# A change to a kernel

A Trainium2 kernel in raw Bass. Each change is traced through the code before it is run; then its result is given, and at the end why.

## The inputs

From the reference program:

~~~python
kernel_name = 'mk_metaformer_d4_conv_nchw384_r4_38385e'
~~~

The reference program's inputs, by name, type and shape:

~~~text
x: float32 [16, 96, 16, 16]
L0_conv_w_large: float32 [96, 1, 13, 13]
L0_conv_w_small: float32 [96, 1, 3, 3]
L0_conv_g_l: float32 [96]
L0_conv_b_l: float32 [96]
L0_conv_m_l: float32 [96]
L0_conv_v_l: float32 [96]
L0_conv_g_s: float32 [96]
L0_conv_b_s: float32 [96]
L0_conv_m_s: float32 [96]
L0_conv_v_s: float32 [96]
L0_conv_g_i: float32 [96]
L0_conv_b_i: float32 [96]
L0_conv_m_i: float32 [96]
L0_conv_v_i: float32 [96]
L0_ffn_gate_w: float32 [96, 4]
L0_ffn_gate_b: float32 [4]
L0_ffn_w1: float32 [4, 96, 384]
L0_ffn_b1: float32 [4, 384]
L0_ffn_w2: float32 [4, 384, 96]
L0_ffn_b2: float32 [4, 96]
L1_conv_Wq: float32 [96, 24]
L1_conv_q_scale: float32 [96]
L1_conv_q_bias: float32 [96]
L1_conv_Wk: float32 [96, 96]
L1_conv_k_scale: float32 [96]
L1_conv_k_bias: float32 [96]
L1_conv_Wv: float32 [192, 96]
L1_conv_v_scale: float32 [192]
L1_conv_v_bias: float32 [192]
L1_conv_Wp: float32 [24, 192]
L1_conv_p_scale: float32 [24]
L1_conv_p_bias: float32 [24]
L1_conv_Wo: float32 [96, 24]
L1_conv_o_scale: float32 [96]
L1_conv_o_bias: float32 [96]
L1_ffn_gate_w: float32 [96, 4]
L1_ffn_gate_b: float32 [4]
L1_ffn_w1: float32 [4, 96, 384]
L1_ffn_b1: float32 [4, 384]
L1_ffn_w2: float32 [4, 384, 96]
L1_ffn_b2: float32 [4, 96]
L2_conv_w_v: float32 [96, 1, 3, 3]
L2_conv_b_v: float32 [96]
L2_conv_w_q: float32 [96, 1, 3, 3]
L2_conv_b_q: float32 [96]
L2_conv_w_k: float32 [96, 1, 3, 3]
L2_conv_b_k: float32 [96]
L2_conv_w_off1: float32 [96, 1, 3, 3]
L2_conv_b_off1: float32 [96]
L2_conv_ln_g: float32 [96]
L2_conv_ln_b: float32 [96]
L2_conv_w_off2: float32 [2, 96]
L2_conv_w_out: float32 [96, 96]
L2_ffn_gate_w: float32 [96, 4]
L2_ffn_gate_b: float32 [4]
L2_ffn_w1: float32 [4, 96, 384]
L2_ffn_b1: float32 [4, 384]
L2_ffn_w2: float32 [4, 384, 96]
L2_ffn_b2: float32 [4, 96]
L3_conv_wq_dw: float32 [96, 1, 3, 3]
L3_conv_wq_bn_g: float32 [96]
L3_conv_wq_bn_b: float32 [96]
L3_conv_wq_bn_m: float32 [96]
L3_conv_wq_bn_v: float32 [96]
L3_conv_wq_pw: float32 [128, 96]
L3_conv_wkv_dw: float32 [96, 1, 3, 3]
L3_conv_wkv_bn_g: float32 [96]
L3_conv_wkv_bn_b: float32 [96]
L3_conv_wkv_bn_m: float32 [96]
L3_conv_wkv_bn_v: float32 [96]
L3_conv_wkv_pw: float32 [256, 96]
L3_conv_wo: float32 [96, 128]
L3_conv_bo: float32 [96]
L3_ffn_W1: float32 [384, 96]
L3_ffn_b1: float32 [384]
L3_ffn_W2: float32 [96, 384]
L3_ffn_b2: float32 [96]
~~~

## The kernel

This version passes the check below. Parts that the changes do not touch are left out, as marked.

~~~python
from contextlib import ExitStack
import numpy as np
import concourse.bass as bass
from concourse import mybir
F32 = mybir.dt.float32
F32R = mybir.dt.float32r
ALU = mybir.AluOpType
ACT = mybir.ActivationFunctionType
AX = mybir.AxisListType
P = 128
C = 96
CB = C + 1
NI = 16
SIDE = 16
PIX = SIDE * SIDE
NT = NI * PIX // P
HALF = C // 2
KL, KS = 13, 3
GC = P // SIDE
NG = C // GC
NE, HID = 4, 4 * C
KC = HID // P
GT = 4
GW = GT * P
HEADS, KD, DH = 6, 16, 32
DS = C // 4
SG = HEADS // 2
# ... lines 28 to 32 left out
def wait(eng, sem, count):
    if isinstance(count, int) and count <= 0:
        return
    eng.wait_ge(sem, count)
class Chain:
    def __init__(self, eng, sem, start=0):
        self.eng, self.sem, self.start, self.n = eng, sem, start, 0
    def sync(self, ins):
        ins.then_inc(self.sem, 1)
        self.n += 1
        self.eng.wait_ge(self.sem, self.start + self.n)
def stay_awake(pe, bank, ident, count):
    for _ in range(count):
        pe.matmul(bank[:, 0:P], ident[:, :], ident[:, :], start=True, stop=True)
def layernorm_stats(dve, chain, tiles, stats, mean, var, eps, rows=P):
    n = len(tiles)
    for j, tile in enumerate(tiles):
        last = dve.bn_stats(stats[0:rows, j, :], tile)
    chain.sync(last)
    s = stats[0:rows, 0:n, :]
    dve.tensor_tensor(mean[0:rows, 0:n], s[:, :, 1], s[:, :, 4], ALU.subtract)
    chain.sync(dve.tensor_tensor(var[0:rows, 0:n], s[:, :, 2], s[:, :, 5], ALU.add))
    dve.scalar_tensor_tensor(out=mean[0:rows, 0:n], in0=mean[0:rows, 0:n], scalar=0.25,
                             in1=mean[0:rows, 0:n], op0=ALU.mult, op1=ALU.mult)
    chain.sync(dve.tensor_scalar(var[0:rows, 0:n], var[0:rows, 0:n], 1.0 / C, eps, ALU.mult, ALU.add))
    chain.sync(dve.tensor_tensor(var[0:rows, 0:n], var[0:rows, 0:n], mean[0:rows, 0:n], ALU.add))
def layernorm_apply(dve, chain, tiles, outs, stats, mean, rstd, rows=P):
    n = len(tiles)
    s = stats[0:rows, 0:n, :]
    chain.sync(dve.tensor_tensor(mean[0:rows, 0:n], s[:, :, 1], s[:, :, 4], ALU.add))
    chain.sync(dve.tensor_scalar(mean[0:rows, 0:n], mean[0:rows, 0:n], 0.5, None, ALU.mult))
    for j, (tile, out) in enumerate(zip(tiles, outs)):
        last = dve.tensor_scalar(out, tile, mean[0:rows, j:j + 1], rstd[0:rows, j:j + 1],
                                 ALU.subtract, ALU.mult)
    return last
class Scope:
    def __init__(self, nc, ctx, tag):
        self.nc, self.ctx, self.tag = nc, ctx, tag
    def sb(self, name, shape, dtype=F32):
        return self.ctx.enter_context(self.nc.sbuf_tensor(f"{self.tag}_{name}", shape, dtype))
    def psum(self, name, shape):
# ... lines 74 to 80 stand in the diff
def load_expert_weights(sp, T, A, n):
    for t, name in zip(T["moe"][n], ("w1", "w2", "gw", "b2")):
# ... lines 83 to 89 stand in the diff
        else:
            sp.dma_start(t[tuple(slice(None) for _ in t.shape)], A[name]).then_inc(T["late_in"], 16)
class WeightWork:
    def __init__(self, s, T, bank):
        self.T, self.bank = T, bank
        self.w1, self.w2 = T["l3_w1"], T["l3_w2"]
        self.w2f = self.w2[:, :, :].rearrange("p k c -> p (k c)")
# ... lines 97 to 99 left out
        self.sg = s.sb("sg", [P, 2, HID])
        self.rs_done, self.mu_in, self.centred, self.signs = (
            s.sem(n) for n in ("rs_done", "mu_in", "centred", "signs"))
    def w2_groups(self, k):
        return self.w2[:, k, 0:QG * (C // QG)].rearrange("p (g r) -> p g r", g=QG)
    def dve_sums(self, dve, chain):
        T, rs, mu = self.T, self.rs, self.mu
# ... lines 107 to 113 stand in the diff
            chain.sync(dve.tensor_reduce(mu[:, 0, :], self.w2_groups(k), AX.X, ALU.add))
            chain.sync(dve.tensor_tensor(rs[:, 1, :], rs[:, 1, :], mu[:, 0, :], ALU.add))
        dve.sem_inc(self.rs_done, 1)
    def pe_means(self, pe):
        pe.wait_ge(self.rs_done, 1)
        pe.matmul(self.bank[:, 0:2 * QG], self.ones[:, :], self.rs[:, :, :].rearrange("p a g -> p (a g)"),
# ... lines 120 to 142 left out
        chain.sync(dve.tensor_tensor(sg[:, 1, 0:KC * C], sg[:, 1, 0:KC * C], w2f, ALU.subtract))
    def dve_binarise(self, dve, chain):
        w1, w2f, sg = self.w1, self.w2f, self.sg
        dve.tensor_tensor(w1[0:C, :], w1[0:C, :], sg[0:C, 0, :], ALU.add)
        dve.tensor_tensor(w2f, w2f, sg[:, 1, 0:KC * C], ALU.add)
def l0_conv(nc, T, A):
# ... lines 149 to 155 stand in the diff
        xt = s.sb("xt", [P, 2 * NG, NI, SIDE + 1])
        band = s.sb("band", [P, 2 * NG, PAIRS, SIDE])
        band_s = s.sb("band_s", [P, 2 * NG, 2, SIDE])
        full = s.sb("full", [P, RF, 2, PAIRS, HC, SIDE])
        bn = s.sb("bn", [P, 4, 3, NG])
        inv = s.sb("inv", [P, 3, NG])
        shift = s.sb("shift", [P, 3, NG])
        eye = s.sb("eye", [P, SIDE])
        eyes = s.sb("eyes", [P, 2 * NG, SIDE])
        own = s.sb("own", [P, HC])
        mhalf = s.sb("mhalf", [P, 3 * NG])
# ... lines 167 to 174 left out
        bp = [s.psum(f"bp{i}", [P, 512]) for i in range(2)]
        front_tp = s.psum("front_tp", [P, 512])
        spread = s.psum("spread", [P, 3, NG, 2])
        x0_in = [s.sem(f"x0_in{h}") for h in range(2)]
        bn_in, w_in, ident_in = (s.sem(n) for n in ("bn_in", "w_in", "ident_in"))
        mhalf_set, v_eps, bn_pow, ln_var, ln_rstd = (s.sem(n) for n in
# ... lines 181 to 188 stand in the diff
        F = T["front"].begin(s, T, 0, front_tp, None)
        block = ctx.enter_context(nc.Block())
        SPLIT = NG - 2
        PIECES = [(g, 0, 2) for g in range(SPLIT)] + [(g, h, h + 1) for h in range(2) for g in range(SPLIT, NG)]
        NP = len(PIECES)
        def piece_cols(n):
            g, lo, hi = PIECES[n]
            return slice(lo * P, hi * P)
        @block.sync
        def _(sp):
            for h in range(2):
                half = slice(h * SIDE, (h + 1) * SIDE)
                sp.dma_start(x0[:, half, :], A["x_rows"][:, half, :]).then_inc(x0_in[h], 16)
# ... lines 202 to 207 stand in the diff
            pool.wait_ge(mhalf_set, 1)
            pool.memset(xt[LOWER, :, :, 0:1], 0.0).then_inc(pads, 1)
            pool.memset(xt[UPPER, :, :, SIDE:SIDE + 1], 0.0).then_inc(pads, 1)
            pool.wait_ge(pads, 2)
            pool.wait_ge(v_eps, 1)
            halves = mhalf[:, :].rearrange("p (k g) -> p k g", k=3)
# ... lines 214 to 216 left out
            factors(0, FIRST)
            for h in range(2):
                half = slice(h * SIDE, (h + 1) * SIDE)
                pool.wait_ge(ln_var, h + 1)
                pool.tensor_tensor(rstd[:, half], var[:, half], mhalf[:, 0:SIDE], ALU.pow).then_inc(ln_rstd, 1)
            factors(FIRST, NG)
# ... lines 223 to 226 left out
        def _(act):
            act.dma_start(bn[:, :, :, :], A["bn"]).then_inc(bn_in, 16)
            act.dma_start(band[:, :, :, :], A["band"]).then_inc(w_in, 16)
            act.dma_start(band_s[:, :, :, :], A["band_s"]).then_inc(w_in, 16)
            act.dma_start(eye[:, :], A["eye"]).then_inc(w_in, 16)
            act.dma_start(own[:, :], A["own"]).then_inc(w_in, 16)
            def fill(g):
# ... lines 234 to 240 stand in the diff
                last.then_inc(full_done, 1)
            def tokens_out(g):
# ... lines 243 to 250 stand in the diff
                act.wait_ge(shift_done, 1 if g < FIRST else 2)
                act.wait_ge(conv_done, n + 1)
                if n >= 2:
                    act.wait_ge(back_done, n - 1)
                act.activation(conv[:, n % 2, cols], cp[g % 2][:, cols], ACT.Identity, bias=shift[:, 0, g:g + 1]
                               ).then_inc(conv_out, 1)
# ... lines 257 to 261 left out
            for n in range(NP):
                if n + 2 < NG:
                    tokens_out(n + 2)
                conv_copy(n)
                if n + 3 < NG:
# ... lines 267 to 275 left out
        def _(dve):
            chain = Chain(dve, dve_step)
# ... lines 278 to 281 left out
            halves = [slice(h * SIDE, (h + 1) * SIDE) for h in range(2)]
# ... lines 283 to 285 left out
            for h, half in enumerate(halves):
# ... lines 287 to 291 left out
                if h == 0:
                    scale_by_gamma(0, slice(0, FIRST))
            def shifts(n, lo, hi):
                gs = slice(lo, hi)
# ... lines 296 to 301 left out
            def merge_bands(n, lo, hi):
                gs, k = slice(2 * lo, 2 * hi), 2 * (hi - lo)
# ... lines 304 to 307 left out
                mid = (KL - KS) // 2 // 2
                bv = band[:, gs, :, :].rearrange("p g j x -> p g (j x)")
                sv = band_s[:, gs, :, :].rearrange("p g j x -> p g (j x)")
                dve.tensor_tensor(bv, bv, factor(0, PAIRS * SIDE), ALU.mult)
# ... lines 312 to 314 left out
                inner = band[:, gs, mid:mid + 2, :].rearrange("p g j x -> p g (j x)")
                chain.sync(dve.tensor_tensor(inner, inner, sv, ALU.add))
                chain.sync(dve.tensor_tensor(band[:, gs, KL // 4, :], band[:, gs, KL // 4, :], eyes[:, gs, :], ALU.add))
                dve.sem_inc(band_done, 1)
            def normalise(c):
# ... lines 320 to 328 left out
                last.then_inc(xn_done, 1)
            merge_bands(0, 0, FIRST)
            normalise(0)
            shifts(0, 0, FIRST)
            dve.sem_inc(shift_done, 1)
            normalise(1)
            scale_by_gamma(1, slice(FIRST, NG))
            normalise(2)
            merge_bands(1, FIRST, NG)
            shifts(1, FIRST, NG)
            dve.sem_inc(shift_done, 1)
            def add_back(n):
                g, lo, hi = PIECES[n]
                dve.wait_ge(back_done, n + 1)
# ... lines 343 to 349 stand in the diff
                if 6 <= n < 6 + NE:
                    F.dve_weights(dve, n - 6)
                if n == NG - 3:
                    work.dve_centre(dve, chain)
                if n == SPLIT + 1:
                    dve.wait_ge(back_out, n + 1)
                    F.dve_stats(dve, chain)
                    work.dve_differences(dve, chain)
# ... lines 358 to 363 stand in the diff
            ident = T["ident"]
            def spread_factors(n, lo, hi):
                pe.wait_ge(inv_done, n + 1)
                for a, own_rows in enumerate((LOWER, UPPER)):
                    for rows in (LOWER, UPPER):
                        last = pe.matmul(spread[rows, :, lo:hi, a], ident[:, own_rows], inv[:, :, lo:hi],
                                         start=True, stop=True)
                last.then_inc(inv_spread, 1)
            def turn(g):
                pe.wait_ge(xn_done, next(c for c in range(len(CHUNKS)) if CHUNKS[c] >= GC * (g + 1)))
                if g >= 2:
                    pe.wait_ge(xt_done, g - 1)
# ... lines 376 to 382 stand in the diff
            def conv_piece(n):
                g, first, end = PIECES[n]
# ... lines 385 to 390 stand in the diff
                    pe.wait_ge(conv_out, n - 1)
                order = [PAIRS // 2] + [j for j in range(PAIRS) if j != PAIRS // 2]
                for m, j in enumerate(order):
                    d = 2 * j - KL // 2
                    lo, hi = max(0, -d - 1), min(SIDE, SIDE - d)
                    for a, rows in enumerate((LOWER, UPPER)):
                        out = cp[g % 2][rows, 0:PIX].rearrange("p (i r) -> p i r", r=SIDE)
                        last = pe.matmul(out[:, images, lo:hi], full[:, g % RF, a, j, :, :].rearrange("p c x -> p (c x)"),
                                         xt[:, 2 * g + a, images, lo + d + 1:hi + d + 1],
                                         start=(m == 0), stop=(m == PAIRS - 1))
                last.then_inc(conv_done, 1)
# ... lines 402 to 411 left out
            spread_factors(0, 0, FIRST)
            turn(0)
            turn(1)
            spread_factors(1, FIRST, NG)
            for n in range(NP):
                conv_piece(n)
                if n + 2 < NG:
# ... lines 419 to 421 left out
                if n == NG - 3:
# ... lines 423 to 425 left out
def reread_half(sp, T, h):
    half = slice(h * NT // 2, (h + 1) * NT // 2)
    rows = T["scratch"][h * (NI // 2) * PIX:(h + 1) * (NI // 2) * PIX, :]
    sp.wait_ge(T["stored"][h], 16)
    sp.dma_start(T["X"][:, half, :], rows.rearrange("(t p) c -> p t c", p=P)).then_inc(T["reread"][h], 16)
# ... lines 431 to 439 left out
def choose_experts(dve, chain, F, p, exp_done, count):
    wide = lambda a: a.unsqueeze(2).broadcast_to([P, GT, NE])
    smax, prob, ge, rank, best = F.smax, F.prob, F.ge, F.rank, F.gate[:, p, :, :]
    wait(dve, exp_done, count)
# ... lines 444 to 447 left out
        last = dve.tensor_tensor(ge[:, d - 1, :, 0:NE - d], prob[:, :, 0:NE - d], prob[:, :, d:NE], ALU.is_ge)
# ... lines 449 to 451 left out
        last = dve.tensor_tensor(rank[:, :, d:NE], rank[:, :, d:NE], ahead, ALU.add)
# ... lines 453 to 462 left out
class ExpertFront:
    def __init__(self, nc, ctx):
# ... lines 465 to 468 left out
        self.xt = s.sb("xt", [CB, 2, GW])
# ... lines 470 to 478 left out
    def begin(self, s, T, layer, tp, gp):
        self.T, self.tp, self.gp = T, tp, gp
        self.w1, _, self.gw, _ = T["moe"][layer]
        self.loaded = T["moe_in"][layer]
        (self.consts, self.var_done, self.rstd_done, self.xn_done, self.turned, self.xt_done, self.xl_done, self.w_high, self.w_low,
         self.gates_in, self.gates_read, self.logit_done, self.exp_done) = (
            s.sem(f"front_{n}") for n in ("consts", "var_done", "rstd_done", "xn_done", "turned", "xt_done", "xl_done", "w_high",
                                          "w_low", "gates_in", "gates_read", "logit_done", "exp_done"))
        return self
    def pool_consts(self, pool):
# ... lines 489 to 491 left out
        pool.memset(self.xt[C:CB, :, :], 1.0).then_inc(self.consts, 1)
        pool.wait_ge(self.consts, 2)
    def act_consts(self, act):
        act.wait_ge(self.consts, 2)
        act.activation(self.xh[C:CB, :, :], self.xt[C:CB, :, :], ACT.Copy)
        act.activation(self.xl[C:CB, :, :], self.xt[C:CB, :, :], ACT.Copy, scale=0.0)
# ... lines 498 to 509 left out
    def dve_apply(self, dve, chain):
        dve.wait_ge(self.rstd_done, 1)
        layernorm_apply(dve, chain, [self.T["X"][:, j, :] for j in range(GT)], [self.xn[:, j, :] for j in range(GT)],
                        self.stats, self.mean, self.rstd).then_inc(self.xn_done, 1)
# ... lines 514 to 517 left out
    def dve_low(self, dve):
        dve.wait_ge(self.xt_done, 1)
        dve.tensor_tensor(self.xl[0:C, 0, :], self.xt[0:C, 0, :], self.xh[0:C, 0, :].bitcast(F32), ALU.subtract
# ... lines 521 to 526 left out
    def act_weights(self, act, e):
        if e == 0:
            act.wait_ge(self.loaded, 64)
        act.activation(self.expert(self.w1h, e), self.expert(self.w1, e), ACT.Copy).then_inc(self.w_high, 1)
    def act_tokens(self, act):
        act.wait_ge(self.turned, 1)
        act.activation(self.xh[0:C, 0, :], self.tp[0:C, :], ACT.Copy)
        act.activation(self.xt[0:C, 0, :], self.tp[0:C, :], ACT.Copy).then_inc(self.xt_done, 1)
    def pe_turn(self, pe):
        pe.wait_ge(self.xn_done, 1)
# ... lines 537 to 539 left out
    def pe_gates(self, pe):
        pe.wait_ge(self.loaded, 64)
        pe.wait_ge(self.xt_done, 1)
        for j in range(GT):
            last = pe.matmul(self.gp[:, j * NE:(j + 1) * NE], self.xt[:, 0, j * P:(j + 1) * P], self.gw[:, :],
                             start=True, stop=True)
        last.then_inc(self.gates_in, 1)
def token_moments(dve, chain, N, lo, hi, eps):
    part = slice(lo, hi)
# ... lines 549 to 556 left out
class SecondFront:
# ... lines 558 to 571 left out
    def begin(self, s, T, tp, bank):
        self.T, self.tp, self.bank = T, tp, bank
        (self.consts, self.var_done, self.rstd_done, self.xn_in, self.xn_done, self.turned, self.x_high, self.xl_done,
         self.w_high, self.w2_in, self.scaled, self.step) = (
            s.sem(f"next_{n}") for n in ("consts", "var_done", "rstd_done", "xn_in", "xn_done", "turned", "x_high",
                                         "xl_done", "w_high", "w2_in", "scaled", "step"))
        return self
    def pool_weights(self, pool):
        T, xn = self.T, self.xn
        wpt, sp_ = T["l1_wpt"], T["l1_sp"]
# ... lines 582 to 588 left out
    def pool_rest(self, pool):
        T = self.T
        wqk, wv, wx, wo = T["l1_wqk"], T["l1_wv"], T["l1_wx"], T["l1_wo"]
        pool.tensor_tensor(wqk[:, :, :, :], wqk[:, :, :, :], T["l1_sqk"][:, :, :, :], ALU.mult).then_inc(self.scaled, 1)
        pool.tensor_tensor(wv[0:C, :], wv[0:C, :], T["l1_sv"][:, :], ALU.mult)
        pool.tensor_tensor(wx[0:C, :], wx[0:C, :], T["l1_so"][:, :], ALU.mult)
        pool.tensor_tensor(wo[:, :], wo[:, :], T["l1_so"][0:DS, :], ALU.mult).then_inc(self.scaled, 1)
# ... lines 596 to 598 left out
    def pool_rstd(self, pool):
        xn, xi, xs, xl = self.xn, self.xi, self.xs, self.xl
        pool.wait_ge(self.var_done, 1)
        for part in (slice(0, 4), slice(4, NT // 2)):
# ... lines 603 to 605 left out
        pool.tensor_copy(xn[:, :, :, C:CT], xn[:, :, :, C - DS:C]).then_inc(self.xn_done, 1)
# ... lines 607 to 624 left out
    def dve_weights(self, dve, chain):
        wx, wqk, bank = self.T["l1_wx"], self.T["l1_wqk"], self.bank
# ... lines 627 to 634 left out
    def pe_turn(self, pe):
        pe.wait_ge(self.xn_done, 1)
# ... lines 637 to 639 left out
    def pe_weights(self, pe):
        wpt, wo, bank = self.T["l1_wpt"], self.T["l1_wo"], self.bank
# ... lines 642 to 646 left out
    def act_weights(self, act):
        act.wait_ge(self.scaled, 1)
        act.activation(self.wh[:, :, :, :].rearrange("p a g n -> p (a g n)"),
                       self.T["l1_wqk"][:, :, :, :].rearrange("p a g n -> p (a g n)"), ACT.Copy).then_inc(self.w_high, 1)
    def act_tokens(self, act):
        act.wait_ge(self.turned, 1)
        act.activation(self.xs[:, :, :].rearrange("p b n -> p (b n)"), self.tp[:, :], ACT.Copy)
        act.activation(self.xi[:, 0:2, :].rearrange("p b n -> p (b n)"), self.tp[:, :], ACT.Copy
                       ).then_inc(self.x_high, 1)
class ThirdFront:
# ... lines 657 to 665 left out
    def begin(self, s, T, tp, bank):
        self.T, self.tp = T, tp
        self.consts, self.var_done, self.rstd_done, self.xn_done, self.turned, self.padded, self.step = (
            s.sem(f"next_{n}") for n in ("consts", "var_done", "rstd_done", "xn_done", "turned", "padded", "step"))
        return self
    def make_taps(self, eng, w):
        shape = [C, SG * KS, DH]
        return eng.tensor_tensor(self.wst[:, w, :, :], self.T["l2_unit"][:, :].unsqueeze(1).broadcast_to(shape),
                                 self.T["l2_stap"][:, w, :].unsqueeze(2).broadcast_to(shape), ALU.mult)
    def stack(self, sp, p, stacked):
        for g in range(SG):
            for r in range(KS):
                sp.dma_start(self.st[DH * r:DH * (r + 1), p % 2, g, 0:PAD + SIDE, :],
                             self.xp[DH * g:DH * (g + 1), p % 2, r:r + PAD + SIDE, :]).then_inc(stacked, 16)
    def sp_tokens(self, sp):
        sp.wait_ge(self.padded, 1)
        self.stack(sp, 0, self.T["stacked"])
# ... lines 683 to 690 left out
    def pool_rstd(self, pool):
        pool.wait_ge(self.var_done, 1)
        for part in (slice(0, GT), slice(GT, NT - GT)):
# ... lines 694 to 702 left out
    def dve_tokens(self, dve, chain):
# ... lines 704 to 707 left out
        ins.then_inc(self.xn_done, 1)
    def dve_weights(self, dve, chain):
        pass
    def pe_turn(self, pe):
        pe.wait_ge(self.xn_done, 1)
# ... lines 713 to 721 left out
    def act_tokens(self, act):
        act.wait_ge(self.consts, 2)
        act.wait_ge(self.turned, 1)
        act.activation(self.xp[:, 0, :, :].rearrange("c (i y) x -> c i y x", i=2)[:, :, 1:SIDE + 1, 1:SIDE + 1],
                       self.tp[0:C, :].rearrange("c (i y x) -> c i y x", i=2, x=SIDE), ACT.Copy
                       ).then_inc(self.padded, 1)
class FourthFront:
# ... lines 729 to 739 left out
    def begin(self, s, T, tp, bank):
        self.T, self.tp, self.bank = T, tp, bank
        (self.consts, self.var_done, self.rstd_done, self.xn_done, self.turned, self.folded, self.vw_in, self.step) = (
            s.sem(f"next_{n}") for n in ("consts", "var_done", "rstd_done", "xn_done", "turned", "folded", "vw_in",
# ... lines 744 to 762 left out
    def pool_rstd(self, pool):
        pool.wait_ge(self.var_done, 1)
        for part in (slice(0, GT), slice(GT, NT - GT)):
# ... lines 766 to 774 left out
    def dve_tokens(self, dve, chain):
# ... lines 776 to 779 left out
        ins.then_inc(self.xn_done, 1)
# ... lines 781 to 784 left out
    def pe_turn(self, pe):
        pe.wait_ge(self.xn_done, 1)
# ... lines 787 to 803 left out
def moe(nc, T, A, layer, follow=None):
    w1, w2, gw, b2 = T["moe"][layer]
    X, ident, F = T["X"], T["ident"], T["front"]
    w1h, w1l, xn, xt, xh, xl, gate = F.w1h, F.w1l, F.xn, F.xt, F.xh, F.xl, F.gate
    STEPS = NT // GT
    UPS = 4
    with ExitStack() as ctx:
# ... lines 811 to 819 left out
        (var_done, rstd_done, logit_done, exp_done, dve_step, xn_done, turned, xt_done, xl_done, gates_in,
         gates_read, up_done, hid_done, down_done, added) = (s.sem(n) for n in names)
        first_step = s.sem("first_step")
# ... lines 823 to 833 left out
        if layer == 0:
            @block.sync
            def _(sp):
                for n in range(1, 3):
                    load_expert_weights(sp, T, A, n)
                for h in range(2):
                    half = slice(h * NT // 2, (h + 1) * NT // 2)
                    rows = T["scratch"][h * (NI // 2) * PIX:(h + 1) * (NI // 2) * PIX, :]
                    sp.wait_ge(added, NE * STEPS // 2 * (h + 1))
                    sp.dma_start(rows.rearrange("(p x) c -> p x c", x=SIDE), X[:, half, :]).then_inc(T["stored"][h], 16)
                    if h == 0:
                        reread_half(sp, T, h)
        if layer == 1:
            @block.sync
            def _(sp):
                follow.sp_tokens(sp)
        @block.gpsimd
        def _(pool):
# ... lines 852 to 873 left out
        def _(dve):
# ... lines 875 to 879 left out
            def apply_of(g, chain):
                wait(dve, rstd_done, g)
                wait(dve, turned, g - 1)
                layernorm_apply(dve, chain, [X[:, GT * g + j, :] for j in range(GT)],
                                [xn[:, j, :] for j in range(GT)], F.stats, F.mean, F.rstd).then_inc(xn_done, 1)
            def low_of(g, p):
                wait(dve, xt_done, g)
# ... lines 887 to 942 left out
        def _(act):
# ... lines 944 to 950 left out
            def turned_out(g, p):
                wait(act, turned, g)
                act.activation(xh[0:C, p, :], tp[0:C, :], ACT.Copy)
                act.activation(xt[0:C, p, :], tp[0:C, :], ACT.Copy).then_inc(xt_done, 1)
# ... lines 955 to 969 left out
        def _(pe):
            def turn(g):
                wait(pe, xn_done, g)
                wait(pe, xt_done, g - 1)
# ... lines 974 to 976 left out
            def gates(g, p):
                wait(pe, xt_done, g)
# ... lines 979 to 1002 left out
            def step(g, p, last):
                for e in range(1, NE):
# ... lines 1005 to 1007 left out
                    if e == NE - 2 and last and follow:
                        pe.wait_ge(xt_done, STEPS - 1)
# ... lines 1010 to 1029 left out
def l1_attention(nc, T, A):
# ... lines 1031 to 1035 left out
    with ExitStack() as ctx:
# ... lines 1037 to 1058 left out
        S = {n: s.sem(n) for n in names}
        F = T["front"].begin(s, T, 1, m1, m1[:, 0:GT * NE])
        block = ctx.enter_context(nc.Block())
        FIRST = NT // 2
# ... lines 1063 to 1065 left out
        def _(sp):
# ... lines 1067 to 1074 left out
        def _(pool):
# ... lines 1076 to 1079 left out
            def twice(b):
                wait(pool, S["xn_in"], b + 1)
                wait(pool, S["x_low"], b - 1)
                pool.tensor_copy(xn[:, b % 2, :, C:CT], xn[:, b % 2, :, C - DS:C]).then_inc(S["xn_done"], 1)
# ... lines 1084 to 1090 left out
            pool.sem_inc(S["xn_done"], BEGUN)
# ... lines 1092 to 1107 left out
        def _(dve):
# ... lines 1109 to 1123 left out
            def ln_apply(b):
                wait(dve, S["rstd_done"], (2 * b >= FIRST) + (2 * b >= FIRST + EIGHT))
# ... lines 1126 to 1214 left out
        def _(act):
            def tokens_out(b):
# ... lines 1217 to 1220 left out
                act.activation(xi[:, b % RX, :], m3[:, 0:PIX], ACT.Copy).then_inc(S["x_high"], 1)
            def unit_high(b, n):
                wait(act, S["unit_in"], 3 * b + n + 1)
                wait(act, S["unit_done"], 3 * (b - 1) + n + 1)
                act.activation(high[:, n, :], unit_bank[n][:, :], ACT.Copy).then_inc(S["unit_high"], 1)
            def maxima_high(b):
                wait(act, S["nm_in"], b + 1)
                wait(act, S["nm_done"], b)
                act.activation(nmh[:, :], m3[:, 0:PIX], ACT.Copy).then_inc(S["nm_high"], 1)
# ... lines 1230 to 1275 left out
        def _(pe):
            def turn_tokens(b):
                wait(pe, S["xn_done"], b + 1)
# ... lines 1279 to 1315 left out
            def turned_scores(b, k):
# ... lines 1317 to 1319 left out
                for m in range(2):
# ... lines 1321 to 1325 left out
                    for i in range(2):
                        rows = slice(KS3 * i, KS3 * (i + 1))
# ... lines 1328 to 1421 left out
def l2_conv(nc, T, A):
# ... lines 1423 to 1427 left out
    ROWS = PAD + SIDE
# ... lines 1429 to 1433 left out
    with ExitStack() as ctx:
# ... lines 1435 to 1439 left out
        on = s.sb("on", [P, C])
# ... lines 1441 to 1466 left out
        S = {n: s.sem(n) for n in names}
        F = T["front"].begin(s, T, 2, tp, tp[:, 0:GT * NE])
# ... lines 1469 to 1476 left out
        def _(sp):
            for p in range(1, NP):
                wait(sp, S["xp_done"], p + 1)
                wait(sp, S["q_in"], p - 1)
                B.stack(sp, p, stacked)
        @block.gpsimd
        def _(pool):
# ... lines 1484 to 1521 left out
        def _(dve):
# ... lines 1523 to 1539 left out
            def normalise(p):
# ... lines 1541 to 1546 left out
                ins.then_inc(S["xn_done"], 1)
# ... lines 1548 to 1557 left out
            def value_taps(p, lo, hi):
# ... lines 1559 to 1561 left out
                for t in range(lo, hi):
                    image = xp[:, p % 2, t // KS:t // KS + ROWS, t % KS:t % KS + SIDE]
# ... lines 1564 to 1585 left out
            dve.sem_inc(S["xn_done"], 1)
# ... lines 1587 to 1623 left out
        def _(act):
# ... lines 1625 to 1669 left out
            def scores_out(p, i):
                wait(act, S["at_in"], 2 * p + i + 1)
                wait(act, S["o_in"], 2 * (p - 1) + i + 1)
                act.activation(at[:, i, :, :].rearrange("p g m -> p (g m)"), mix[i][0:BLK, 0:N3 * KPIX],
                               ACT.Copy, scale=L2_SCALE).then_inc(S["at_out"], 1)
            def outputs_out(p, i):
                wait(act, S["o_in"], 2 * p + i + 1)
                wait(act, S["y_in"], 2 * (p - 1) + i + 1)
                act.activation(oc[:, i, :], mix[i][0:C, N3 * KPIX:N3 * KPIX + PIX], ACT.Copy).then_inc(S["o_out"], 1)
# ... lines 1679 to 1703 left out
        def _(pe):
            def turn(p):
                wait(pe, S["xn_done"], p + 1)
# ... lines 1707 to 1844 left out
def l3_conv(nc, T, A):
# ... lines 1846 to 1848 left out
    FIRST = NT - GT
    with ExitStack() as ctx:
# ... lines 1851 to 1873 left out
        S = {n: s.sem(n) for n in names}
# ... lines 1875 to 1878 left out
        def _(pool):
# ... lines 1880 to 1884 left out
            def add_bias(b):
                wait(pool, S["xn_done"], b + 1)
# ... lines 1887 to 1913 left out
        def _(dve):
# ... lines 1915 to 1929 left out
            def ln_apply(b):
                wait(dve, S["rstd_done"], 1 if 2 * b >= FIRST else 0)
# ... lines 1932 to 1936 left out
                last.then_inc(S["xn_done"], 1)
# ... lines 1938 to 1946 left out
            def conv_kv(b):
                wait(dve, S["tap_done"], b + 1)
                y3 = ykv[:, b % 2, :].rearrange("c (y x) -> c y x", x=SIDE)
                for t in range(1, TAPS):
                    image = xp[:, b % 2, t // KS:t // KS + SIDE, t % KS:t % KS + SIDE]
                    ins = dve.scalar_tensor_tensor(out=y3, in0=image, scalar=taps[:, 1, t:t + 1], in1=y3,
# ... lines 1953 to 1972 left out
            dve.sem_inc(S["xn_done"], 2)
            for st in range(-2, NI + 2):
# ... lines 1975 to 1984 left out
                if st == 3:
                    ln_stats(FIRST, NT)
                if live(st):
                    mask_ktv(st)
                if st == NI - 1:
                    dve.wait_ge(S["d_done"], NI)
                    dve.tensor_reduce(dtot[:, :], dsum[:, :, :, :].rearrange("p b t h -> p (b t h)"), AX.X, ALU.add
                                      ).then_inc(S["tot_done"], 1)
                if st == NI:
                    dve.wait_ge(S["m0_in"], 1)
                    chain.sync(dve.tensor_scalar(m0[:, :], tp[:, 0:1], L3_SCALE, None, ALU.mult))
                    dve.wait_ge(S["bias_done"], NI)
                    dve.wait_ge(S["y_out"], NI - 1)
# ... lines 1998 to 2003 left out
            dve.wait_ge(S["y_out"], NI)
# ... lines 2005 to 2010 left out
        def _(act):
            def tokens_out(b):
# ... lines 2013 to 2015 left out
                act.activation(xp[:, b % 2, 1:SIDE + 1, 1:SIDE + 1],
                               tp[0:C, 0:PIX].rearrange("c (y x) -> c y x", x=SIDE), ACT.Copy
# ... lines 2018 to 2028 left out
            def kv_out(b):
                wait(act, S["kv_in"], b + 1)
                for t, bank in enumerate((kv0, kv1)):
                    ins = act.activation(kv[:, 2 * b + t, :], bank[:, 0:VW], ACT.Copy)
                ins.then_inc(S["kv_out"], 1)
            def heads_out(b):
                wait(act, S["z_in"], b + 1)
                wait(act, S["y_in"], b)
                act.activation(zt[:, :], zp[:, 0:PIX], ACT.Copy, scale=L3_SCALE).then_inc(S["zt_out"], 1)
            act.sem_inc(S["xp_done"], 1)
            for st in range(-2, NI + 1):
# ... lines 2040 to 2050 left out
        def _(pe):
            def turn(b):
                wait(pe, S["xn_done"], b + 1)
# ... lines 2054 to 2102 left out
            for st in range(-2, NI + 1):
# ... lines 2104 to 2117 left out
                if st == NI - 1:
                    pe.wait_ge(S["tot_done"], 1)
                    pe.wait_ge(S["xp_done"], NI)
                    pe.matmul(tp[:, 0:1], ones[:, :], dtot[:, :], start=True, stop=True).then_inc(S["m0_in"], 1)
            stay_awake(pe, qp, ident, 20)
def l3_ffn(nc, T, A, out):
# ... lines 2124 to 2128 left out
    with ExitStack() as ctx:
        s = Scope(nc, ctx, "l3f")
        w1, w2, b2 = T["l3_w1"], T["l3_w2"], T["l3_b2"]
# ... lines 2132 to 2134 left out
        VW = slice(2 * INNER, 2 * INNER + C)
        xt = T["l3_xt"]
# ... lines 2137 to 2150 left out
        names = ("consts", "var_done", "pow_done", "rstd_done", "dve_step", "xn_done", "turned",
                 "xt_done", "up_in", "up_max", "up_out", "max_done", "max_in", "top_done", "top_in", "gam_done",
                 "gam_new", "clipped", "hid_done", "down_in", "y_read", "y_done", "stored0", "stored1", "tail")
        S = {n: s.sem(n) for n in names}
# ... lines 2155 to 2158 left out
        def _(sp):
            sp.dma_start(out[:, QT:NT, :], X[:, QT:NT, :]).then_inc(S["tail"], 16)
            for g in range(QG):
                sp.wait_ge(S["y_done"], g + 1)
                sp.dma_start(out[:, TG * g:TG * (g + 1), :], y[:, g % 2, :, :]).then_inc(S[f"stored{g % 2}"], 16)
            sp.wait_ge(S["tail"], 16)
            sp.wait_ge(S["stored0"], 16 * ((QG + 1) // 2))
            sp.wait_ge(S["stored1"], 16 * (QG // 2))
        @block.gpsimd
        def _(pool):
            for g in range(1, QG):
                part = slice(TG * g, TG * (g + 1))
# ... lines 2171 to 2177 left out
        def _(dve):
            chain = Chain(dve, S["dve_step"])
# ... lines 2180 to 2264 left out
        def _(act):
            def normalise(g):
# ... lines 2267 to 2272 left out
                ins.then_inc(S["xn_done"], 1)
            def tokens_out(g):
                wait(act, S["turned"], g + 1)
                wait(act, S["up_in"], MS * (g - 1))
                act.activation(xt[0:C, g % 2, 0:512], tp[0][0:C, :], ACT.Copy)
                act.activation(xt[0:C, g % 2, 512:TOKS], tp[1][0:C, 0:TB], ACT.Copy).then_inc(S["xt_done"], 1)
            def ups_out(g):
                for m in range(MS):
                    wait(act, S["up_max"], MS * g + m + 1)
                    k, lo, n = m // 2, 512 * (m % 2), (512, TB)[m % 2]
                    act.activation(hid[:, g % 2, k, lo:lo + n], up[m % UPS][:, 0:n], ACT.Copy
# ... lines 2284 to 2300 left out
        def _(pe):
# ... lines 2302 to 2308 left out
            def turn(g):
                wait(pe, S["xn_done"], g)
                wait(pe, S["xt_done"], g)
# ... lines 2312 to 2314 left out
            def ups(g):
                wait(pe, S["xt_done"], g + 1)
                for m in range(MS):
                    wait(pe, S["up_out"], MS * g + m - UPS + 1)
                    k, lo, n = m // 2, 512 * (m % 2), (512, TB)[m % 2]
                    pe.matmul(up[m % UPS][:, 0:n], w1[:, k * P:(k + 1) * P], xt[:, g % 2, lo:lo + n],
# ... lines 2321 to 2347 left out
                downs(i, 2)
            top_in(QG + 1)
            top_out(QG + 1)
def build(nc, A, out):
    with ExitStack() as ctx:
        s = Scope(nc, ctx, "all")
        T = {"X": s.sb("X", [P, NT, C]), "ident": s.sb("ident", [P, P])}
# ... lines 2355 to 2364 stand in the diff
        T["moe_in"] = [s.sem(f"moe_in{n}") for n in range(3)]
        before = nc.snapshot_sems()
        T["front"] = ExpertFront(nc, ctx)
        l0_conv(nc, T, A)
        with ExitStack() as second:
            T["second"] = SecondFront(nc, second)
            moe(nc, T, A, 0, T["second"])
# ... lines 2372 to 2380 left out
        with ExitStack() as ctx3:
# ... lines 2382 to 2386 left out
            T["l3_xt"] = s3.sb("xt", [CB, 2, TG * P])
            l3_conv(nc, T, A)
            l3_ffn(nc, T, A, out)
def layouts(v):
# ... lines 2391 to 2393 left out
    A = {"ident": np.eye(P, dtype=f)}
    A["x_rows"] = np.ascontiguousarray(
        np.transpose(x.reshape(2, 8, C, SIDE, SIDE), (1, 3, 0, 4, 2)).reshape(P, NT, C))
    def band(w):
        k = w.shape[-1]
        out = np.zeros((GC, SIDE, NG, k, SIDE), f)
        wg = w.reshape(NG, GC, k, k)
# ... lines 2401 to 2405 left out
        return out.reshape(P, NG, k, SIDE)
    def by_pairs(a, first):
        k = a.shape[2]
        out = np.zeros((2, P // 2, 2 * NG, (first + k + 1) // 2, SIDE), f)
        halves = np.transpose(a.reshape(2, P // 2, NG, k, SIDE), (1, 2, 0, 3, 4)).reshape(P // 2, 2 * NG, k, SIDE)
        for r in range(k):
            out[(first + r) % 2, :, :, (first + r) // 2] = halves[:, :, r]
        return out.reshape(P, 2 * NG, -1, SIDE)
    A["band"] = by_pairs(band(v["L0_conv_w_large"]), 0)
    A["band_s"] = by_pairs(band(v["L0_conv_w_small"]), 1)
    bn = np.stack([np.stack([v[f"L0_conv_{a}_{b}"] for b in "lsi"]) for a in "gbmv"])
    bn = np.transpose(bn.reshape(4, 3, NG, GC), (3, 0, 1, 2))
    A["bn"] = np.ascontiguousarray(np.repeat(bn, SIDE, axis=0))
    A["eye"] = np.concatenate([np.tile(np.eye(SIDE, dtype=f), (GC // 2, 1)), np.zeros((P // 2, SIDE), f)])
    A["own"] = np.tile(np.repeat(np.eye(GC // 2, dtype=f), SIDE, axis=0), (2, 1))
# ... lines 2421 to 2428 left out
    def stacked(w):
        w = w.reshape(w.shape[:-1] + (SG, 2, 1, KD))
        out = np.zeros(w.shape[:-4] + (SG, 2, KS3 // KD, KD), f)
        out[..., 0:3, :] = w
        return out.reshape(w.shape[:-4] + (SG, P))
    c = {k[8:]: a for k, a in v.items() if k.startswith("L1_conv_")}
    def rows(w, bias):
        out = np.zeros((P, w.shape[1]), f)
# ... lines 2437 to 2439 left out
    wq, wk = rows(c["Wq"].T, c["q_bias"]), rows(c["Wk"].T, c["k_bias"])
    wq[C:CT] = wq[C - DS:C]
    A["l1_wqk"] = stacked(np.stack([wq, wk], axis=1))
    scale = np.ones((P, 2, HEADS * KD), f)
    scale[0:CT] = np.stack([c["q_scale"], c["k_scale"]])
    A["l1_sqk"] = stacked(scale)
# ... lines 2446 to 2455 left out
    A["l1_wv"] = rows(c["Wv"].T, c["v_bias"])[0:CT + 1]
    A["l1_sv"] = np.broadcast_to(c["v_scale"][None], (C, HEADS * DH))
    A["l1_wpt"] = c["Wp"]
    A["l1_sp"] = np.stack([c["p_scale"], c["p_bias"]], axis=1)
    A["l1_wo"] = c["Wo"].T
    A["l1_wx"] = rows(c["Wo"].T, c["o_bias"])[0:CT + 1]
    A["l1_so"] = np.broadcast_to(c["o_scale"][None], (C, C))
# ... lines 2463 to 2477 left out
    px, py = np.arange(P) % SIDE, np.arange(P) // SIDE
# ... lines 2479 to 2490 left out
    A["l3_w1"] = np.concatenate([v["L3_ffn_W1"].T, v["L3_ffn_b1"][None]])
    A["l3_w2"] = np.transpose(v["L3_ffn_W2"].T.reshape(KC, P, C), (1, 0, 2))
    A["l3_b2"] = np.broadcast_to(v["L3_ffn_b2"][None], (P, C))
    return {k: np.ascontiguousarray(a) for k, a in A.items()}
def kernel(**inputs):
# ... lines 2496 to 2499 left out
    A = {name: nc.dram_tensor(name, a.shape, F32, kind="ExternalInput").ap() for name, a in arrays.items()}
# ... lines 2501 to 2503 left out
    return np.ascontiguousarray(y.reshape(P, NI, 2, C).transpose(1, 3, 2, 0).reshape(NI, C, SIDE, SIDE))
~~~

## The check

Each version is built for the chip and then run in the instruction-level simulator with its race detector on. The run must end, and the outputs must be finite and agree with the reference within bounds. A version can fail by a data race, a semaphore race, a deadlock, NaN or inf, wrong values, a read of memory that it has not written, or a refusal by the build. The simulator fills memory that was never written with NaN and refuses most reads of bytes that still belong to an earlier tile.

## Change 1, to the kernel above

~~~diff
--- before.py
+++ after.py
@@ -74,7 +74,8 @@
         return self.ctx.enter_context(self.nc.psum_tensor(f"{self.tag}_{name}", shape, F32))
     def sem(self, name):
         return self.nc.alloc_semaphore(name=f"{self.tag}_{name}")
-LATE = ("l3_w1", "l3_w2", "l3_b2", "l1_wqk", "l1_sqk", "l1_wv", "l1_sv", "l1_wpt", "l1_sp", "l1_wo", "l1_wx", "l1_so",
+QUANT = ("l3_w1", "l3_w2")
+LATE = ("l3_b2", "l1_wqk", "l1_sqk", "l1_wv", "l1_sv", "l1_wpt", "l1_sp", "l1_wo", "l1_wx", "l1_so",
         "l1_low", "l1_sel", "l2_taps", "l2_bias", "l2_lnp", "l2_woff", "l2_ref", "l2_coord", "l2_mask", "l2_mask2",
         "l2_wout", "l2_stap", "l2_unit",
         "l3_taps", "l3_bn", "l3_wq", "l3_wkv", "l3_wvt", "l3_wo", "l3_bo", "l3_mask")
@@ -83,7 +84,10 @@
         sp.dma_start(t[tuple(slice(None) for _ in t.shape)], A[f"{name}_{n}"]).then_inc(T["moe_in"][n], 16)
 def load_weights(sp, T, A):
     load_expert_weights(sp, T, A, 0)
-    for name in LATE:
+    for name in QUANT:
+        sp.dma_start(T[name][tuple(slice(None) for _ in T[name].shape)], A[name]).then_inc(T["quant_in"], 16)
+def load_late(sp, T, A, lo, hi):
+    for name in LATE[lo:hi]:
         t = T[name]
         if name == "l3_wkv":
             sp.dma_start(t[:, 0:2 * INNER], A[name]).then_inc(T["late_in"], 16)
@@ -107,7 +111,7 @@
         dve.memset(self.ones[:, :], 1.0)
         dve.memset(rs[:, :, :], 0.0)
         chain.sync(dve.memset(self.sg[:, :, :], 0.0))
-        dve.wait_ge(T["late_in"], 16 * len(LATE))
+        dve.wait_ge(T["quant_in"], 16 * len(QUANT))
         g1 = self.w1[0:C, 0:QG * (HID // QG)].rearrange("c (g r) -> c g r", g=QG)
         dve.tensor_reduce(rs[0:C, 0, :], g1, AX.X, ALU.add)
         for k in range(KC):
@@ -149,7 +153,7 @@
     with ExitStack() as ctx:
         s = Scope(nc, ctx, "l0c")
         x0 = T["X"]
-        RF, FIRST, HC, PAIRS = 6, 3, GC // 2, (KL + 1) // 2
+        RF, FIRST, HC, PAIRS, TWICE = 6, 3, GC // 2, (KL + 1) // 2, 4
         LOWER, UPPER = slice(0, P // 2), slice(P // 2, P)
         CHUNKS = (0, 2 * GC, 6 * GC, C)
         xn = s.sb("xn", [P, 2, C, SIDE])
@@ -181,8 +185,9 @@
             ("mhalf_set", "v_eps", "bn_pow", "ln_var", "ln_rstd"))
         pads, shift_done, inv_done, inv_spread = (s.sem(n) for n in ("pads", "shift_done", "inv_done",
                                                                     "inv_spread"))
-        dve_step, band_done, full_done, xn_done = (s.sem(n) for n in
-            ("dve_step", "band_done", "full_done", "xn_done"))
+        dve_step, band_done, full_done, last_done, xn_done = (s.sem(n) for n in
+            ("dve_step", "band_done", "full_done", "last_done", "xn_done"))
+        shifted = [s.sem(f"shifted{n}") for n in range(2)]
         turned, xt_done, conv_done, conv_out, back_done, back_out = (s.sem(n) for n in
             ("turned", "xt_done", "conv_done", "conv_out", "back_done", "back_out"))
         work = WeightWork(s, T, tp[0])
@@ -202,6 +207,15 @@
             sp.dma_start(T["ident"][:, :], A["ident"]).then_inc(ident_in, 16)
             sp.wait_ge(w_in, 64)
             load_weights(sp, T, A)
+            flat = xt[:, :, :, :].rearrange("p g i r -> p (g i r)")
+            each, size, count = 2 * NI * (SIDE + 1), len(LATE), NG - TWICE
+            sp.wait_ge(pads, 2)
+            for n in range(count):
+                g = TWICE + n
+                sp.wait_ge(xt_done, g + 1)
+                sp.dma_start(flat[UPPER, each * g:each * (g + 1) - 1], flat[LOWER, each * g + 1:each * (g + 1)]
+                             ).then_inc(shifted[n % 2], 16)
+                load_late(sp, T, A, size * n // count, size * (n + 1) // count)
         @block.gpsimd
         def _(pool):
             pool.memset(mhalf[:, :], -0.5).then_inc(mhalf_set, 1)
@@ -234,7 +248,7 @@
                 act.wait_ge(band_done, 1 if g < FIRST else 2)
                 if g >= RF:
                     act.wait_ge(conv_done, g - RF + 1)
-                for k in range(HC):
+                for k in range(HC if g < FIRST else HC - 1):
                     last = act.activation(full[:, g % RF, :, :, k, :].rearrange("p a j x -> p (a j) x"),
                                           band[:, 2 * g:2 * g + 2, :, :].rearrange("p a j x -> p (a j) x"), ACT.Copy,
                                           scale=own[:, k:k + 1])
@@ -243,8 +257,10 @@
                 act.wait_ge(turned, g + 1)
                 image = tp[g % 2][:, :].rearrange("p (a i r) -> p (a i) r", a=2, r=SIDE)
                 x = xt[:, 2 * g:2 * g + 2, :, :].rearrange("p a i r -> p (a i) r")
-                act.activation(x[LOWER, :, 1:SIDE + 1], image[LOWER, :, :], ACT.Copy)
-                act.activation(x[UPPER, :, 0:SIDE], image[UPPER, :, :], ACT.Copy).then_inc(xt_done, 1)
+                last = act.activation(x[LOWER, :, 1:SIDE + 1], image[LOWER, :, :], ACT.Copy)
+                if g < TWICE:
+                    last = act.activation(x[UPPER, :, 0:SIDE], image[UPPER, :, :], ACT.Copy)
+                last.then_inc(xt_done, 1)
             def conv_copy(n):
                 g, lo, hi = PIECES[n]
                 cols = piece_cols(n)
@@ -343,7 +359,17 @@
                 x = back[:, lo:hi, :, GC * g:GC * (g + 1)]
                 dve.tensor_tensor(x, bp[n % 2][:, piece_cols(n)].rearrange("p (h c x) -> p h x c", h=hi - lo, x=SIDE), x,
                                   ALU.add).then_inc(back_out, 1)
+            def fill_last(g):
+                if g >= RF:
+                    dve.wait_ge(conv_done, g - RF + 1)
+                k = HC - 1
+                dve.tensor_scalar(full[:, g % RF, :, :, k, :].rearrange("p a j x -> p (a j) x"),
+                                  band[:, 2 * g:2 * g + 2, :, :].rearrange("p a j x -> p (a j) x"), own[:, k:k + 1],
+                                  None, ALU.mult).then_inc(last_done, 1)
+            dve.wait_ge(band_done, 2)
             for n in range(NP):
+                if n + 3 < NG:
+                    fill_last(n + 3)
                 add_back(n)
                 if n == NG - 4:
                     work.dve_sums(dve, chain)
@@ -358,6 +384,7 @@
                     F.dve_apply(dve, chain)
                 if n == SPLIT + 2:
                     work.dve_binarise(dve, chain)
+            dve.wait_ge(T["late_in"], 16 * len(LATE))
             F.dve_low(dve)
         @block.tensor
         def _(pe):
@@ -376,7 +403,7 @@
                 for a in range(2):
                     for h in range(2):
                         x = xn[:, h, GC * g + HC * a:GC * g + HC * (a + 1), :].rearrange("p c x -> p (c x)")
-                        for rows in (LOWER, UPPER):
+                        for rows in (LOWER, UPPER) if g < TWICE else (LOWER,):
                             last = pe.matmul(tp[g % 2][rows, (2 * a + h) * P:(2 * a + h + 1) * P], x, ident[:, :],
                                              start=True, stop=True)
                 last.then_inc(turned, 1)
@@ -385,6 +412,10 @@
                 images = slice(first * NI // 2, end * NI // 2)
                 pe.wait_ge(xt_done, g + 1)
                 pe.wait_ge(full_done, g + 1)
+                if g >= FIRST:
+                    pe.wait_ge(last_done, g - FIRST + 1)
+                if g >= TWICE:
+                    pe.wait_ge(shifted[(g - TWICE) % 2], 16 * ((g - TWICE) // 2 + 1))
                 if n == 0:
                     pe.wait_ge(pads, 2)
                 if n >= 2:
@@ -2355,10 +2386,10 @@
         T["scratch"] = nc.dram_tensor("conv_scratch", [NT * P, C], F32).ap()
         T["moe"] = [(s.sb(f"w1_{n}", [CB, NE * KC, P]), s.sb(f"w2_{n}", [P, NE * KC, C]),
                      s.sb(f"gw_{n}", [CB, NE]), s.sb(f"b2_{n}", [P, NE, C])) for n in range(3)]
-        for name in LATE:
+        for name in QUANT + LATE:
             shape = list(A[name].shape)
             T[name] = s.sb(name, [C, 2 * INNER + C] if name == "l3_wkv" else shape)
-        T["late_in"] = s.sem("late_in")
+        T["quant_in"], T["late_in"] = s.sem("quant_in"), s.sem("late_in")
         T["stacked"] = s.sem("stacked")
         T["stored"] = [s.sem(f"stored{h}") for h in range(2)]
         T["reread"] = [s.sem(f"reread{h}") for h in range(2)]
~~~

### Trace

1. The diff, in order.
- `QUANT` takes `l3_w1`, `l3_w2` out of `LATE`.
- `load_weights` sends the expert weights of layer 0 and `QUANT` (semaphore `quant_in`); `load_late` sends a slice of `LATE` (`late_in`).
- `dve_sums` waits on `quant_in`.
- `TWICE = 4`; semaphores `last_done`, `shifted0`, `shifted1` are added.
- SP copies `xt` LOWER to UPPER for g = 4..11 and interleaves the late loads.
- `fill` on ACT does 3 of 4 values of k for g >= 3.
- `tokens_out` drops the UPPER write for g >= 4.
- DVE gets `fill_last`, `wait_ge(band_done, 2)` and a `late_in` wait before `F.dve_low`.
- PE writes `tp` LOWER only for g >= 4; `conv_piece` gets two waits.
- `build` allocates `QUANT + LATE` and `quant_in`.

2. Load counts. The new `LATE` has 10 names on its first line, 10 on the second, 3 on the third and 8 on the fourth: 31. `count = NG - TWICE` = 12 - 4 = 8. The bounds 31n//8 are 0, 3, 7, 11, 15, 19, 23, 27, 31, so each name is sent once. Both branches of the `l3_wkv` test increment by 16, for a total of 496, which equals `16 * len(LATE)`. `quant_in` reaches 32 from two DMAs, and the wait asks for all 32. No partial count is used in either place.

3. Who reads the weights earlier than before? `dve_sums`, `dve_centre`, `dve_differences` and `dve_binarise` work on `l3_w1`, `l3_w2` and their own scratch. `wait_ge(T["quant_in"], 32)` in `dve_sums` at n = 8 precedes them. The l1, l2 and l3_b2 tensors are used in later functions. DVE does not leave the l0 block until `dve.wait_ge(T["late_in"], 16 * len(LATE))`, so they have landed by its end. Printed l0 lines show no other reader.

4. Geometry of the shift. `xt` is [128, 24, 16, 17], so `each` = 2*16*17 = 544 elements per g. The DMA sets upper[k] = lower[k+1] for k = 0..542 of that group. LOWER has zero in column 0 and pixels in 1..16. UPPER thus gets pixels in 0..15, and column 16 receives the next row's column 0, which is zero. The last column 16 (k = 543) is not copied, but Pool's `memset(xt[UPPER, :, :, SIDE:SIDE + 1], 0.0)` wrote it. For g = 4 the range is 2176..2718, for g = 11 it is 5984..6526 of 6528. Nothing is out of bounds. Source and destination partitions are disjoint, both sides are SBUF, and the two slices have 543 elements. The flattening keeps partitions in dim 0.

5. Is LOWER the same image as UPPER would have been? In `turn` the old loop used the same `x` and `ident` for both `rows`, so the halves of `tp` were equal. The copy is equivalent.

6. Order around the shift. `sp.wait_ge(pads, 2)` puts the DMA behind both memsets, including its overwrite of UPPER column 16. `sp.wait_ge(xt_done, g + 1)` puts it behind the LOWER activation. In `tokens_out`, `last` is the LOWER activation for g >= 4 and carries the increment; for g < 4 it is the UPPER one on the same FIFO engine. ACT no longer writes UPPER for g >= 4, so no second writer remains. `xt` has no ring, so no earlier reader is overtaken.

7. Can increments of two shift DMAs mix? The Trainium skill's DMA page warns that two DMAs in flight on one semaphore let a wait pass early. `shifted[0]` serves g = 4, 6, 8, 10 with waits 16, 32, 48, 64; `shifted[1]` serves 5, 7, 9, 11 likewise. The DMA for g = 6 needs `xt_done` >= 7, which needs `turned` >= 7. The prologue turns 0 and 1, and the guard `if n + 2 < NG` fits turn(n + 2); its body is left out. With that body, turn 6 follows `conv_piece(4)`, whose wait for `shifted[0]` >= 16 has passed. Middle trip: turn 8 follows piece 6, which needed 32. Last: turn 10 follows piece 8 (48) and turn 11 follows piece 9, which needed `shifted[1]` >= 48. Alternate DMAs on a semaphore are ordered through PE, ACT and SP. Pieces 12 and 13 repeat waits already met.

8. Stale `tp` rows. From g = 4 the UPPER rows of `tp` keep old data. Its ACT reader is the `if g < TWICE` activation only, so they are not read as tokens. `turn(g)` waits `xt_done` >= g - 1; for g = 4 that is 3, after the UPPER read of g = 2. `WeightWork` shares `tp[0]`, but its printed matmul writes all rows itself with its own columns.

9. `fill_last` operands. `full[:, slot, :, :, 3, :]` has a-stride 7*4*16 = 448 and j-stride 64, and 7*64 = 448, so `(a j)` merges. Shape is [128, 14, 16] on both sides, all fp32 in SBUF, with a [P, 1] scalar from `own`. This multiplies as ACT's `scale=own` did. ACT writes k = 0, 1, 2 and DVE writes k = 3: disjoint bytes. For g < 3 ACT still writes all four.

10. Is `own` loaded when DVE reads it? Four DMAs count on `w_in`. DVE's `w_in` wait is not printed. The body of `fill` shown in the diff waits on `band_done` but has no `w_in` wait before reading `own`, which suggests that DVE waited for `w_in` before raising it, and DVE itself reads `band` and `band_s` in `merge_bands`. The deciding line is left out; the printed structure leaves only small doubt. For `band`, the final write goes through `chain.sync` before `sem_inc(band_done, 1)`, so the same-engine read is ordered too.

11. Ring of `full`. Slot g % 6. For g = 3, 4, 5 it is the first use. For g = 6 DVE waits `conv_done` >= 1 (piece 0), for g = 8 >= 3, for g = 11 >= 6 (piece 5). Each is the last reader of that slot, and pieces below 10 have n = g. PE waits `last_done` >= g - 2: g = 3 needs 1 and g = 11 needs 9; DVE makes 9 increments at n = 0..8. Exact.

12. Could the new waits close a cycle? `conv_piece(3)` needs `fill_last(3)`, at DVE n = 0 before any `add_back`; the preceding `merge_bands(1, ...)` needs the second spread, issued before the PE loop. `fill_last(n + 3)` comes after `add_back(n - 1)`, needing `back_done` >= n, while PE is blocked at piece n + 3. The back calls are in left-out lines, but through the `conv_out` and `back_done` waits piece n + 3 needed that same `back_done` >= n before this change too. `fill_last(11)` at n = 8 comes after `F.dve_weights` for experts 0 and 1 at n = 6, 7. ACT's matching calls are left out; a cycle would need ACT to defer expert 0's past `conv_copy(10)` or expert 1's past `conv_copy(11)`. `dve_sums` waits only on early loads and comes after the last `fill_last`. SP waits on `pads` and `xt_done`, which Pool and ACT supply without it until piece 4; PE then needs shift 4, whose source turn 4 was issued after piece 2. Shift 5 needs turn 5, after piece 3. No printed cycle.

13. The end of DVE. `late_in` needs SP to reach n = 7, so `xt_done` >= 12, from turn 11 after piece 9. DVE reaches this wait after all pieces, so it terminates. Four semaphores are added; the total cannot be formed from the printed lines. SBUF allocations do not grow: the same tensors are created.

14. Weighing. No fault is certain on the printed lines. The riskiest access is PE reading `xt` UPPER written by DMA, with two semaphores reused. It is closed by `pe.wait_ge(shifted[(g - TWICE) % 2], 16 * ((g - TWICE) // 2 + 1))` together with the turn order of step 7. The remaining doubts are the unseen ACT placement of `act_weights` and the unseen `w_in` wait. The forecast is that the version passes.

Verdict before the run: it passes the check (chance of passing: 88 in 100).

### Result

The version passed the check.

## Why change 1 passed

A near version failed with a semaphore race:

~~~text
SemaphoreRace: SP (I-69) increments semaphore 129:l0c_shifted from 16 to 32 and is not ordered after PE (I-687)'s wait for it >= 16, which can be met by SP (I-64) (incremented it to 16) and also by this update: on hardware the wait may pass after either.
~~~

From that version to this one:

~~~diff
--- before.py
+++ after.py
@@ -186,6 +186,7 @@
         pads, shift_done, inv_done, inv_spread = (s.sem(n) for n in ("pads", "shift_done", "inv_done",
                                                                     "inv_spread"))
-        dve_step, band_done, full_done, last_done, xn_done, shifted = (s.sem(n) for n in
-            ("dve_step", "band_done", "full_done", "last_done", "xn_done", "shifted"))
+        dve_step, band_done, full_done, last_done, xn_done = (s.sem(n) for n in
+            ("dve_step", "band_done", "full_done", "last_done", "xn_done"))
+        shifted = [s.sem(f"shifted{n}") for n in range(2)]
         turned, xt_done, conv_done, conv_out, back_done, back_out = (s.sem(n) for n in
             ("turned", "xt_done", "conv_done", "conv_out", "back_done", "back_out"))
@@ -214,5 +215,5 @@
                 sp.wait_ge(xt_done, g + 1)
                 sp.dma_start(flat[UPPER, each * g:each * (g + 1) - 1], flat[LOWER, each * g + 1:each * (g + 1)]
-                             ).then_inc(shifted, 16)
+                             ).then_inc(shifted[n % 2], 16)
                 load_late(sp, T, A, size * n // count, size * (n + 1) // count)
         @block.gpsimd
@@ -415,5 +416,5 @@
                     pe.wait_ge(last_done, g - FIRST + 1)
                 if g >= TWICE:
-                    pe.wait_ge(shifted, 16 * (g - TWICE + 1))
+                    pe.wait_ge(shifted[(g - TWICE) % 2], 16 * ((g - TWICE) // 2 + 1))
                 if n == 0:
                     pe.wait_ge(pads, 2)
~~~

The easiest place to break was the handshake from the SP shift DMAs to PE. The DMA for group g waits only for `xt_done` >= g + 1, and turn 5 comes after piece 3 (the turn call itself is in left-out lines). The group 5 DMA can therefore be in flight before PE has passed the piece 4 wait.

With one `shifted` semaphore, that DMA takes the count from 16 to 32 while PE waits for 16. The message has exactly this form: an update from 16 to 32 is the second shift DMA, so the pair is groups 4 and 5. The rule is the message's: a wait must not be reachable by an update that is ordered neither after it nor after the increments that it counts. The Trainium skill's DMA page gives the chip reason: partial counts of two DMAs in flight add up, so 16 does not prove that either has landed.

`shifted[n % 2]` leaves group 6 as the next user of `shifted[0]`. Its DMA needs `xt_done` >= 7, hence turn 6, which PE issues after the piece 4 wait for 16. Likewise 8 follows the wait for 32 and 10 the wait for 48; groups 7, 9 and 11 follow the same pattern on `shifted[1]`.

The one element per group that the DMA skips, the last of UPPER column 16, stays zero through Pool's memset, which PE's `pe.wait_ge(pads, 2)` at piece 0 orders before its reads; `sp.wait_ge(pads, 2)` orders the DMA's writes to the rest of that column after the memset.

The trace in hindsight. The forecast was right. Step 7 decided it: it asked whether two shift DMAs could mix on one semaphore and ordered alternate DMAs through PE, ACT and SP. In the near version consecutive DMAs shared the semaphore, and between those this order is absent. Steps 7 and 12 used the left-out call after `if n + 2 < NG`. Step 10 inferred DVE's `w_in` wait from structure, and step 12 left ACT's placement of its weight work open. The pass settles both in the simulator: `own` was ordered before `fill_last`, and no cycle formed. The bank sharing of `WeightWork` in step 8 also raised no error. Behaviour on a chip was not run.

To carry over. When a chain of DMAs feeds another engine through a semaphore, check that the DMA making the next increment can be issued only after the consumer has passed its previous wait on that semaphore, or only after the increments which that wait counts. If producers run one step ahead, alternating two semaphores is enough only when the step-after-next producer depends on that wait or on the increments it counts.
